# A change to a kernel

A Trainium2 kernel in raw Bass. Each change is traced through the code before it is run; then its result is given, and at the end why.

## The inputs

From the reference program:

~~~python
kernel_name = 'mk_early_fusion_d1_tok_img768_r4_b605f3'
~~~

The reference program's inputs, by name, type and shape:

~~~text
x: float32 [32, 3, 96, 96]
txt: float32 [32, 128, 192]
L0_tok_ln_gamma: float32 [3840]
L0_tok_ln_beta: float32 [3840]
L0_tok_W: float32 [192, 3840]
L0_tok_b: float32 [192]
L0_attn_w_key: float32 [512, 192]
L0_attn_w_value: float32 [512, 192]
L0_attn_w_query: float32 [512, 192]
L0_attn_w_gate: float32 [8, 192]
L0_attn_w_out: float32 [192, 512]
L0_ffn_norm_w: float32 [192]
L0_ffn_router_w: float32 [8, 192]
L0_ffn_gate_w: float32 [8, 384, 192]
L0_ffn_up_w: float32 [8, 384, 192]
L0_ffn_down_w: float32 [8, 192, 384]
~~~

## The kernel

This version passes the check below. Parts that the changes do not touch are left out, as marked.

~~~python
import itertools
from contextlib import ExitStack
import concourse.bass as bass
from concourse import mybir
ALU = mybir.AluOpType
ACT = mybir.ActivationFunctionType
AX = mybir.AxisListType
F32 = mybir.dt.float32
F32R = mybir.dt.float32r
BF16 = mybir.dt.bfloat16
I32 = mybir.dt.int32
U32 = mybir.dt.uint32
P = 128
B = 32
D = 192
DH = 96
GRID = 6
NPATCH = GRID * GRID
CH = 3
PARTS = 5
PFEAT = 16 * 16 * PARTS * CH
SEQ = 164
TQ = 4
TILES = SEQ // TQ
PTILES = NPATCH // TQ
CHUNK = 16
TEXT0 = 2 * CHUNK
HEAD_S = 3 * CHUNK
CT_TILES = CHUNK // TQ
CHUNKS = -(-SEQ // CHUNK)
NH = 8
DK = 64
SPAD = CHUNKS * CHUNK
NE = 8
DE = 384
FC = DE // P
REGION = TILES * P + P
SLOTS = TILES * 2 + NE - 1
# ... lines 39 to 44 left out
WRITE = 0.1
C_KEY, C_TOK = 0, CHUNKS
C_MASK = C_TOK + TILES
C_STAT = C_MASK + CHUNK
# ... lines 49 to 51 left out
C_PAD = C_DEST + TILES
# ... lines 53 to 55 left out
C_ONE = C_PICK + CHUNK
C_ALL = C_ONE + 2
WCOLS = 30
# ... lines 59 to 72 stand in the diff
class Steps:
    def __init__(self, eng, sem):
        self.eng, self.sem, self.base, self.n = eng, sem, 0, 0
# ... lines 76 to 83 left out
    def link(self, ins):
        self.mark(ins)
        self.wait()
def build(nc, pixels, bands, text, W, bias, attn_w, par, norm_w, router_w, gu_w, down_w, consts, out):
    with ExitStack() as ctx:
        ctx.enter_context(nc.allow_non_contiguous_dma("small transposed parameters"))
        base0 = nc.sbuf_base + (-nc.sbuf_base) % 64
        top = [base0]
        def at(name, shape, dt, offset):
            return nc.alloc_sbuf_tensor_at(name, shape, dt, offset=offset)
# ... lines 94 to 103 left out
        def sem(name):
            return ctx.enter_context(nc.semaphore(name))
        r_w = room(NE * 3 * 2 * DE * 4 + NE * FC * 2 * D * 4)
        r_hres = room(TILES * D * 4)
        r_kv = room(2 * 2 * CHUNKS * P * 4)
        r_gh = room(2 * 2 * NH * D * 4)
        imgT = at("imgT", [P, 8, 4, CH, P], F32, r_w)
        band = [at(f"band{i}", [P, CH, 16, 64], F32, r_w + 49152 + 12288 * i) for i in range(2)]
        wraw = at("wraw", [P, WCOLS, D], F32, r_gh)
        aw = at("aw", [P, 3584], F32, r_gh)
        wkT = aw[0:DH, 0:1024].rearrange("p (m f) -> p m f", m=2)
        wvT = aw[0:DH, 1024:2048].rearrange("p (m f) -> p m f", m=2)
        wq = aw[:, 2048:2816].rearrange("p (c d) -> p c d", d=D)
        woT = aw[:, 2816:3584].rearrange("p (c d) -> p c d", d=D)
        x0 = at("x0", [P, D], F32, r_gh + 14336)
        x0n = at("x0n", [P, D], F32, r_gh + 15104)
        x0T = at("x0T", [DH, 2, SPAD], F32, r_gh + 15872)
        sqjunk = at("sqjunk", [P, CH, 16, 32], BF16, r_gh + 17280 + 1536)
        k0T, v0T = (at(n, [P, 4, SPAD], F32, r_gh + 17280 + 2816 * i) for i, n in enumerate(("k0T", "v0T")))
        r_wd = r_w + NE * 3 * 2 * DE * 4
        wa = at("wa", [P, NE * 3 * 2 * DE], F32R, r_w)
# ... lines 125 to 131 stand in the diff
        biasr = at("biasr", [1, D], F32, r_kv + 20096)
        rowsb = at("rowsb", [2, 2, D], F32, r_kv + 20864)
        keysT = at("keysT", [DH, 2, CHUNKS, P], F32, r_kv)
        valsT = at("valsT", [DH, 2, CHUNKS, P], F32, r_kv + 2 * CHUNKS * P * 4)
        hres = at("hres", [P, TILES * D], F32, r_hres)
        sm = at("sm", [P, 512], F32, r_gh + 4096)
        arow = [at(f"arow{i}", [P, D], F32, r_gh + 6144 + 768 * i) for i in range(2)]
        crow = [at(f"crow{i}", [P, XC], F32, r_gh + 7680 + 800 * i) for i in range(2)]
        xfd = [at(f"xf{p}", [P, CT_TILES, DROW], F32, r_gh + 9280 + 3136 * p) for p in range(XBUF)]
        r_ffn = r_kv
        xh = [at(f"xh{i}", [P, 2 * P], F32R, r_ffn + 1024 * i) for i in range(2)]
        xl = [at(f"xl{i}", [P, 2 * P], F32R, r_ffn + 2048 + 1024 * i) for i in range(2)]
        sg = [at(f"sg{i}", [P, DE], F32, r_ffn + 4096 + 1536 * i) for i in range(2)]
        hh = [at(f"hh{i}", [P, DE], F32, r_ffn + 7168 + 1536 * i) for i in range(2)]
        hth = [at(f"hth{i}", [P, DE], F32R, r_ffn + 10240 + 1536 * i) for i in range(2)]
        htl = [at(f"htl{i}", [P, DE], F32R, r_ffn + 13312 + 1536 * i) for i in range(2)]
        ysb = [at(f"ysb{i}", [P, D], F32, r_ffn + 16384 + 768 * i) for i in range(2)]
        ylo = [at(f"ylo{i}", [P, D], F32, r_ffn + 17920 + 768 * i) for i in range(2)]
        yall = at("yall", [P, TILES * 2 * D], F32, r_w)
        r_fix = top[0]
        top[0] = r_gh
# ... lines 153 to 161 left out
        top[0] = r_fix
        cst = sb("cst", [P, C_ALL])
        ident = sb("ident", [P, P])
# ... lines 165 to 167 left out
        sumwb, constb = scb[:, 0, :], scb[:, 1, :]
        onesf = sb("onesf", [P, P])
        qpar = sb("qpar", [P, Q_ALL])
        wgR = qpar[0:DH, Q_GATE:Q_NORM].rearrange("p (m f) -> p m f", m=2)
        nwab = qpar[:, Q_NORM:Q_GB]
# ... lines 173 to 181 left out
        sd2 = sb("sd2", [P, 48])
# ... lines 183 to 191 left out
        rs = sb("rs", [P, CHUNKS, 2, 4])
# ... lines 193 to 201 left out
        xT = [at("xT0", [DH, 2, 512], F32, r_xT0), at("xT1", [DH, 2, 512], F32, r_gh)]
        tmp = [at(f"tmp{i}", [P, D], F32, r_xT0 + 2048 + 768 * i) for i in range(2)]
# ... lines 204 to 214 left out
        bank = [ctx.enter_context(nc.psum_tensor(f"bank{i}", [P, 512], F32)) for i in range(5)]
# ... lines 216 to 219 left out
        RK = 2 * AC
        s_attw, s_cst, s_par, s_bias, s_txt, s_x0 = (sem(n) for n in (
            "attn_weights_in", "consts_in", "params_in", "bias_in", "text_in", "batch0_in"))
# ... lines 223 to 230 stand in the diff
        s_wprep, s_row, s_rowm, s_spread, s_rowout = (sem(n) for n in (
            "patch_weights_ready", "row_mm", "rows_masked", "row_spread", "row_out"))
        s_router = sem("router_centred")
        s_sq = sem("squares")
        s_pat, s_patout, s_pv, s_psd = sem("patch_mm"), sem("patch_read"), sem("patch_var"), sem("patch_std")
        s_ptok = sem("patch_tokens")
        s_v0, s_sd0, s_x0n, s_x0t, s_x0T = (sem(n) for n in ("var0", "std0", "x0_norm", "x0T_mm", "x0T_out"))
# ... lines 238 to 245 stand in the diff
        s_rt, s_rows = sem("rows_mm"), sem("rows_out")
        s_o, s_h2, s_z, s_nu, s_ns, s_st0 = (sem(n) for n in (
            "attn_mm", "h2_ready", "router_sums", "state_mm", "state_ready", "state_zeroed"))
# ... lines 249 to 251 left out
        s_hi, s_lo, s_cnt = sem("expert_high"), sem("expert_low"), sem("counts_ready")
# ... lines 253 to 262 left out
        s_yg = [sem(f"results_in{i}") for i in range(-(-TILES // GROUP))]
        s_fin, s_out = sem("final_ready"), [sem("out_stored_sp"), sem("out_stored_act")]
        out_q = out.rearrange("b (n q) d -> q b n d", q=TQ)
        hres3 = hres.rearrange("p (n d) -> p n d", d=D)
        block = ctx.enter_context(nc.Block())
        def seat(h):
            return NH // 2 * (h % 2) + h // 2
        def wcol(dr):
            return 6 * (dr + 1) + (0, 0, 3, 6)[dr + 1]
# ... lines 272 to 284 left out
        def nt(c):
            return min(CT_TILES, TILES - CT_TILES * c)
        def scattered(c):
# ... lines 288 to 296 stand in the diff
                          ydram[2 * P * t:2 * P * (t + n), :].rearrange("(n p k) d -> p n (k d)", p=P, k=2)
                          ).then_inc(s_yg[t // GROUP], 16)
        def store_results(eng, side):
            for t in range(0, TILES, GROUP):
                n = min(GROUP, TILES - t)
                eng.wait_ge(s_fin, t + n)
                for q in (2 * side, 2 * side + 1):
                    eng.dma_start(out_q[q][:, t:t + n, :], hres3[32 * q:32 * q + 32, t:t + n, :]).then_inc(s_out[side], 16)
        @block.sync
        def _(sp):
            for i in range(2):
                sp.dma_start(wraw[:, 15 * i:15 * i + 15, :], W[:, 15 * i:15 * i + 15, :]).then_inc(s_wraw[i], 16)
            for i in range(2):
# ... lines 310 to 337 stand in the diff
                n = sp.value_load(cti[0:1, 1, e:e + 1], min_val=0, max_val=TILES * P)
                sp.dma_start(disp[bass.ds(n + e * REGION, P), :], zrow[:]).then_inc(s_zf, 16)
            sp.wait_ge(s_zf, 16 * (NE + 1))
            sp.wait_ge(s_tab, 1)
            for p in range(XBUF):
                for j in range(4):
                    n = len([c for c in range(p, CHUNKS, XBUF) if 4 * c + j < TILES])
                    sp.wait_ge(s_scat[p][j], 32 * n)
            def load_slot(s, b, first=False):
                if not first:
                    sp.wait_ge(s_xst, s - 1)
                    sp.wait_ge(s_dest, s - 1)
                row = sp.value_load(tab[0:1, 0, bass.ds(s, 1)], min_val=0, max_val=NE * REGION)
                sp.dma_start(xs[b][:, 0:D], disp[bass.ds(row, P), 0:D]).then_inc(s_xs[b], 16)
                sp.dma_start(xs[b][:, D:2 * P + 3], disp[bass.ds(row, P), D1:DROW]).then_inc(s_xs[b], 16)
            load_slot(0, 0, True)
            load_slot(1, 1, True)
            with sp.Fori(0, SLOTS // 2 - 1) as i:
# ... lines 356 to 359 left out
            for b in range(2):
                sp.wait_ge(s_ys[b], 16 * ((SLOTS + 1 - b) // 2))
# ... lines 362 to 364 left out
            for side in range(2):
                sp.wait_ge(s_out[side], 16 * 2 * -(-TILES // GROUP))
        @block.scalar
        def _(act):
# ... lines 369 to 375 left out
            def square(out, src, k):
                nc.scalar.activation(out, src, ACT.Square, accum_out=sc[:, k // 12, k % 12:k % 12 + 1]).then_inc(s_sq, 1)
                act.wait_ge(s_sq, next(square_n))
            def squares(p):
                i, j = p // 3, p % 3
                lines = (0, 1) if i == 0 else (i + 1,)
                if j == 0:
                    for b in lines:
                        act.wait_ge(s_band[b], 16)
                for b in lines:
# ... lines 386 to 391 stand in the diff
            def std_text(g):
                a, b = LN_GROUPS[g]
                act.wait_ge(s_v1, g + 1)
                nc.scalar.activation(std1[:, a:b], mvt[:, a:b, 1], ACT.Sqrt, bias=cst[:, C_EPS:C_EPS + 1]).then_inc(s_sd1, 1)
            def add_norm(g):
                act.wait_ge(s_r1, g + 1)
                for t in range(*LN_GROUPS[g]):
# ... lines 399 to 434 stand in the diff
                act.wait_ge(s_t, 2 * c + half + 1)
                if c >= 2:
                    act.wait_ge(s_nu, c - 1)
                w = P * min(2, nt(c) - 2 * half)
                nc.scalar.copy(xT[c % 2][:, :, 256 * half:256 * half + w],
                               bank[1][0:DH, :].rearrange("p (m s) -> p m s", m=2)[:, :, 0:w]).then_inc(s_xT, 1)
            for g in range(2):
                act.wait_ge(s_kv, 2 * NH + NH + g - 1)
                nc.scalar.copy(keysT[:, :, 0:3, 64 * g:64 * g + 64],
                               bank[4 + g][0:DH, 0:384].rearrange("p (m c s) -> p m c s", m=2, c=3)).then_inc(s_kvout, 1)
            xT_out(0, 0)
            xT_out(0, 1)
            def rows(c):
# ... lines 448 to 450 left out
                nc.scalar.activation(crow[c % 2][:], bank[7][:, D:D + XC], ACT.Copy,
                                     scale=kgate[:, c:c + 1]).then_inc(s_rows, 1)
                nc.scalar.copy(arow[c % 2][:], bank[7][:, 0:D]).then_inc(s_rows, 1)
# ... lines 454 to 457 left out
            def std2(c):
                act.wait_ge(s_v2, c + 1)
                v = mv2[:, 0:nt(c), 1]
                nc.scalar.activation(sq[:, 0, 0:nt(c)], v, ACT.Sqrt, bias=cst[:, C_EPS:C_EPS + 1])
                nc.scalar.activation(sq[:, 1, 0:nt(c)], v, ACT.Sqrt, scale=1.0 + RMS_EPS,
                                     bias=cst[:, C_EPS + 1:C_EPS + 2]).then_inc(s_sd2, 1)
            def norm2(c):
                act.wait_ge(s_s2, c + 1)
                n, x = nt(c), c % XBUF
                if c >= XBUF:
                    for j in range(n):
                        act.wait_ge(s_scat[x][j], scattered(c))
                nc.scalar.copy(xfd[x][:, 0:n, D + 1:DROW],
                               cst[:, C_DEST + 4 * c:C_DEST + 4 * c + n].unsqueeze(2).to_broadcast([P, n, 2]))
                nc.scalar.copy(xfd[x][:, 0:n, D], idxf[:, 8 * c:8 * c + 2 * n].rearrange("p (j k) -> p j k", k=2)[:, :, 0])
                for j in range(n):
                    nc.scalar.activation(xfd[c % XBUF][:, j, 0:D], hres3[:, 4 * c + j, :], ACT.Identity,
                                         scale=rs[:, c, 1, j:j + 1], bias=bb[:, c, 1, j:j + 1]).then_inc(s_xf, 1)
            def add_norm2(c):
                for j in range(nt(c)):
# ... lines 478 to 499 stand in the diff
            for c in range(CHUNKS):
                if c + 1 < CHUNKS:
                    xT_out(c + 1, 0)
                for n in turn_units(2 * c):
# ... lines 504 to 510 stand in the diff
                for n in turn_units(2 * c + 1):
                    high(n)
                if c + 2 < CHUNKS:
                    rows(c + 2)
# ... lines 515 to 520 stand in the diff
                if "x" in parts:
                    act.wait_ge(s_xst, k + 3)
                    nc.scalar.copy(xh[b][:], bank[5][:, 0:2 * P]).then_inc(s_xh, 1)
                if "s" in parts:
                    act.wait_ge(s_gu, k + 2)
                    nc.scalar.activation(sg[1 - b][:], bank[2 * (1 - b)][:, 0:DE], ACT.Silu).then_inc(s_sg, 1)
                if "h" in parts:
                    act.wait_ge(s_ht, k + 1)
                    nc.scalar.copy(hth[b][:], bank[4][:, 0:DE]).then_inc(s_hth, 1)
                if "t" in parts:
# ... lines 531 to 534 left out
                    nc.scalar.copy(ylo[o][:], bank[6 + o][:, D:2 * D]).then_inc(s_ylo, 1)
# ... lines 536 to 538 left out
            for g in range(GROUP, TILES, 2 * GROUP):
                load_results(act, g)
            act.wait_ge(s_w, 1)
            nc.scalar.activation(top8[:, 0:8 * TILES], top8[:, 0:8 * TILES], ACT.Exp).then_inc(s_exp, 1)
            store_results(act, 1)
        @block.gpsimd
        def _(pool):
            pool.memset(onesf[:], 1.0).then_inc(s_pool, 1)
            pool.memset(ident[:], 0.0).then_inc(s_pool, 1)
# ... lines 548 to 578 left out
        def _(pe):
# ... lines 580 to 587 left out
            def patch(p):
                i, j = p // 3, p % 3
                if p == 0:
                    pe.wait_ge(s_wprep, 1)
# ... lines 592 to 602 stand in the diff
            pe.wait_ge(s_rowm, 1)
            pe.matmul(bank[4][:, 0:2 * D], onesf[0:2, :], rowsb[:].rearrange("p k d -> p (k d)"), start=True, stop=True
                      ).then_inc(s_spread, 1)
            pe.wait_ge(s_cons, 1)
            pe.wait_ge(s_router, 1)
# ... lines 608 to 620 stand in the diff
                return ins
            def values_of(h, m, which):
                o = 64 * (h % 2)
                return ((wq, k0T), (woT, v0T))[which][0][o:o + 64, h // 2, DH * m:DH * m + DH]
# ... lines 625 to 631 stand in the diff
                    for o in range(2):
                        ins = pe.matmul(bank[4 + 2 * (hp % 2) + o][0:DH, w * m:w * m + w], values_of(2 * hp + o, m, which),
                                        (k0T, v0T)[which][64 * o:64 * o + 64, hp, TEXT0:SPAD], start=True, stop=True)
                        if m:
                            ins.then_inc(s_kv, 1)
            def head_kv(which, hp):
                for m in range(2):
                    for o in range(2):
                        ins = pe.matmul(bank[4 + 2 * which + o][0:DH, 192 * m:192 * m + 192].rearrange(
                                            "p (c f) -> p c f", c=3)[:, :, CHUNK * hp:CHUNK * hp + CHUNK],
                                        values_of(2 * hp + o, m, which), (k0T, v0T)[which][64 * o:64 * o + 64, hp, 0:HEAD_S],
# ... lines 643 to 660 stand in the diff
                pe.matmul(bank[2][0:DH, o[0]:o[1]], onesf[:, 0:DH], selr[:, 1].rearrange("p n q -> p (n q)"),
                          start=True, stop=False)
                for n in range(PTILES):
# ... lines 664 to 678 stand in the diff
            for which in range(2):
                pe.wait_ge((s_k0head, s_v0head)[which], 1)
                for hp in range(4):
                    head_kv(which, hp)
            def turn(c, half):
                tiles = range(4 * c + 2 * half, 4 * c + min(nt(c), 2 * half + 2))
                pe.wait_ge(s_h1, 32 + min(9, tiles[-1] + 1))
                if c or half:
                    pe.wait_ge(s_xT, 2 * c + half)
                for jj, t in enumerate(tiles):
                    for m in range(2):
                        ins = pe.transpose(bank[1][0:DH, 256 * m + P * jj:256 * m + P * jj + P],
                                           hres3[:, t, DH * m:DH * m + DH], ident[:])
                ins.then_inc(s_t, 1)
            def rows(c):
                if c:
                    pe.wait_ge(s_rows, 2 * c)
                for k in range(4):
                    pe.transpose(bank[7][:, DH * k:DH * k + DH], (keysT, valsT)[k // 2][:, k % 2, c, :], ident[0:DH, 0:DH])
                for m in range(2):
                    ins = pe.matmul(bank[7][:, 2 * D:2 * D + NE], valsT[:, m, c, :], rwsc[:, m, :],
                                    start=(m == 0), stop=(m == 1))
                ins.then_inc(s_rt, 1)
            def scores(c):
# ... lines 703 to 706 left out
                for m in range(2):
                    ins = pe.matmul(bank[0][:, 0:w], keysT[:, m, c, :], xT[c % 2][:, m, 0:w], start=(m == 0), stop=(m == 1))
# ... lines 709 to 721 left out
            def state(c):
                pe.wait_ge(s_ns, c + 1)
                for m in range(2):
                    ins = pe.matmul(bank[4][0:DH, XC * m:XC * m + XC], arow[c % 2][:, DH * m:DH * m + DH], crow[c % 2][:],
                                    start=False, stop=True, skip_group_check=True)
                ins.then_inc(s_nu, 1)
# ... lines 728 to 734 stand in the diff
            pe.wait_ge(s_st0, 1)
            for c in range(CHUNKS):
                if c + 1 < CHUNKS:
# ... lines 738 to 773 left out
            pe.wait_ge(s_lo, UNITS)
# ... lines 775 to 780 left out
            def step(k, b, parts="xght"):
# ... lines 782 to 788 left out
                if "g" in parts:
# ... lines 790 to 792 left out
                    for which in range(2):
                        high, low, rest = (wa[:, bass.ds(e * (6 * DE) + 2 * DE * r + DE * which, DE)] for r in range(3))
                        acc = bank[2 * o + which][:, 0:DE]
# ... lines 796 to 808 left out
                if "t" in parts:
# ... lines 810 to 812 left out
                    for c in range(FC):
                        both = bass.ds(e * (FC * 2 * D) + c * 2 * D, 2 * D)
                        high = bass.ds(e * (FC * 2 * D) + c * 2 * D, D)
# ... lines 816 to 826 left out
        def _(v):
# ... lines 828 to 831 left out
            for dr in range(-1, 3):
                if dr in (-1, 1):
                    v.wait_ge(s_wraw[(dr + 1) // 2], 16)
# ... lines 835 to 851 left out
            v.tensor_tensor(rowsb[:], bank[4][0:2, 0:D].unsqueeze(1).to_broadcast([2, 2, D]),
                            ident[0:2, 0:2].unsqueeze(2).to_broadcast([2, 2, D]), ALU.mult).then_inc(s_rowm, 1)
            v.wait_ge(s_rw8, 32)
            st.link(v.tensor_tensor(rw8[:], rw8[:], nw8[:], ALU.mult))
            st.link(v.tensor_reduce(rwm[:], rw8[:], AX.X, ALU.add))
            st.link(v.tensor_scalar(rwm[:], rwm[:], 1.0 / D, None, ALU.mult))
            v.tensor_scalar(rw8[:], rw8[:], rwm[:], None, ALU.subtract).then_inc(s_router, 1)
# ... lines 859 to 862 left out
            st.mark(v.memset(rs[:], 1.0))
# ... lines 864 to 867 left out
            v.memset(x0T[:], 0.0).then_inc(s_zpad, 1)
            st.wait()
            v.wait_ge(s_spread, 2)
            st.mark(v.tensor_copy(scb[:].rearrange("p k d -> p (k d)"), bank[4][:, 0:2 * D]))
            router = bank[7][0:DH, 0:2 * NE].rearrange("p (m e) -> p m e", m=2)
            for i in range(2):
# ... lines 874 to 883 stand in the diff
                st.link(v.tensor_reduce(var, sc[:, j, 3 * i + 1:3 * i + 5], AX.X, ALU.add))
                st.link(v.tensor_tensor(q, mean, mean, ALU.mult))
                st.link(v.tensor_scalar(var, var, 1.0 / PFEAT, LN_EPS, ALU.mult, ALU.add))
                v.tensor_tensor(sd2[:, 16 + p:17 + p], var, q, ALU.subtract).then_inc(s_pv, 1)
# ... lines 888 to 901 stand in the diff
                for t in tiles:
                    st.mark(v.bn_stats(stats[:, t - at, :], hres3[:, t, :]))
                st.wait_apart()
                for t in tiles:
                    ins = v.bn_aggr(mvt[:, t, :], stats[:, t - at, :])
                return ins
            def stats1(g):
                a, b = LN_GROUPS[g]
                if g == 0:
                    v.wait_ge(s_txt, 16)
                bn1(range(a, b), a).then_inc(s_v1, 1)
            def scale1(g):
# ... lines 914 to 916 left out
                st.mark(v.reciprocal(rstd1[:, a:b], std1[:, a:b]))
                st.link(v.tensor_scalar(den1[:, a:b], std1[:, a:b], 1.0, None, ALU.add))
                st.mark(v.tensor_scalar(a1[:, a:b], rstd1[:, a:b], 1.0, None, ALU.add))
                v.scalar_tensor_tensor(out=b1[:, a:b], in0=mvt[:, a:b, 0], scalar=-1.0, in1=rstd1[:, a:b],
# ... lines 921 to 928 stand in the diff
                    scale1(p - 1)
                if p == 4:
# ... lines 931 to 934 left out
                    v.wait_ge(s_attw, 16)
                    st.link(v.tensor_reduce(wqm[:], wq, AX.X, ALU.add))
                    st.link(v.tensor_scalar(wqm[:], wqm[:], 1.0 / D, None, ALU.mult))
                    v.tensor_tensor(wq, wq, wqm[:].unsqueeze(2).to_broadcast([P, 4, D]), ALU.subtract).then_inc(s_wqc, 1)
                if p == 5:
                    v.wait_ge(s_sd0, 1)
# ... lines 941 to 976 stand in the diff
            v.tensor_tensor(kgate[:], kgate[:], cst[:, C_KEY:C_KEY + CHUNKS], ALU.mult).then_inc(s_kgr, 1)
            for g in range(2):
                v.wait_ge(s_kv, 3 * NH + NH + g - 1)
                v.tensor_copy(valsT[:, :, 0:3, 64 * g:64 * g + 64],
                              bank[6 + g][0:DH, 0:384].rearrange("p (m c s) -> p m c s", m=2, c=3)).then_inc(s_vvout, 1)
            v.wait_ge(s_kvout, NH + 2)
            v.memset(bank[4][0:DH, 0:2 * XC], 0.0).then_inc(s_st0, 1)
            st.wait()
            def mask(c):
                w = P * nt(c)
                v.wait_ge(s_sc, c + 1)
                v.tensor_tensor(sm[:, 0:w].rearrange("p (t b) -> p t b", b=B),
                                bank[0][:, 0:w].rearrange("p (t b) -> p t b", b=B),
                                cst[:, C_MASK:C_MASK + TQ * nt(c)].unsqueeze(2).to_broadcast([P, TQ * nt(c), B]),
                                ALU.mult).then_inc(s_sm, 1)
            def residual(c):
                for j in range(nt(c)):
# ... lines 994 to 996 left out
                    v.scalar_tensor_tensor(out=hres3[:, n, :], in0=pair4[:, j // 2, j % 2, 0:D], scalar=aD[:, n:n + 1],
                                           in1=hres3[:, n, :], op0=ALU.mult, op1=ALU.add).then_inc(s_h2, 1)
# ... lines 999 to 1013 left out
            def picks(c):
# ... lines 1015 to 1034 left out
                v.tensor_tensor_scan(ecs[:].rearrange("p e j -> p (e j)"), smask[:].rearrange("p e j -> p (e j)"),
                                     eb[:].rearrange("p e j -> p (e j)"), 0.0, ALU.mult, ALU.add).then_inc(s_e, 1)
                v.wait_ge(s_e, c + 1)
            def places(c):
# ... lines 1039 to 1042 left out
                st.link(v.tensor_tensor(ohm[:, 0:16 * n].rearrange("p (j k e) -> p j k e", k=2, e=NE),
                                        oh[:, 0:16 * n].rearrange("p (j k e) -> p j k e", k=2, e=NE),
                                        bank[6][:, RK:RK + NE * n].rearrange("p (e j) -> p j e", e=NE).unsqueeze(2)
                                        .to_broadcast([P, n, 2, NE]), ALU.mult))
# ... lines 1047 to 1050 left out
                v.scalar_tensor_tensor(out=posu[x][:, 0:2 * n], in0=fi, scalar=float(REGION), in1=rk,
                                       op0=ALU.mult, op1=ALU.add).then_inc(s_pos, 1)
            def scale2(c):
                n = nt(c)
                v.wait_ge(s_sd2, c + 1)
                st.link(v.reciprocal(rs[:, c, :, 0:n], sq[:, :, 0:n]))
                st.mark(v.tensor_scalar(a2[:, c, 0:n], rs[:, c, 0, 0:n], 1.0, None, ALU.add))
# ... lines 1058 to 1079 stand in the diff
                    low(n)
                residual(c)
                sums(c)
# ... lines 1083 to 1087 left out
                for n in turn_units(2 * c + 1):
                    low(n)
# ... lines 1090 to 1116 left out
            def step(k, b, parts="xght"):
                if "x" in parts:
# ... lines 1119 to 1124 left out
                    v.tensor_tensor(xl[b][:], bank[5][:, 0:2 * P], xh[b][:].bitcast(F32), ALU.subtract).then_inc(s_xlo, 1)
                if "g" in parts:
                    o = 1 - b
                    v.wait_ge(s_sg, k + 2)
                    v.tensor_tensor(hh[o][:], sg[o][:], bank[2 * o + 1][:, 0:DE], ALU.mult).then_inc(s_hh, 1)
                if "h" in parts:
                    v.wait_ge(s_hth, k + 1)
                    v.tensor_tensor(htl[b][:], bank[4][:, 0:DE], hth[b][:].bitcast(F32), ALU.subtract).then_inc(s_htl, 1)
# ... lines 1133 to 1143 left out
            v.tensor_tensor(t3, t3, esum[:].unsqueeze(2).to_broadcast([P, TILES, 8]), ALU.subtract).then_inc(s_w, 1)
# ... lines 1145 to 1149 left out
            v.wait_ge(s_upd, TILES)
# ... lines 1151 to 1168 left out
def shape_constants():
# ... lines 1170 to 1179 left out
    for k in range(24):
        dr, s = k // 6 - 1, k // 3 % 2
# ... lines 1182 to 1206 left out
        for dr in range(-1, 3):
# ... lines 1208 to 1257 left out
~~~

## The check

Each version is built for the chip and then run in the instruction-level simulator with its race detector on. The run must end, and the outputs must be finite and agree with the reference within bounds. A version can fail by a data race, a semaphore race, a deadlock, NaN or inf, wrong values, a read of memory that it has not written, or a refusal by the build. The simulator fills memory that was never written with NaN and refuses most reads of bytes that still belong to an earlier tile. The race detector takes semaphore waits and drains, with what follows from them, as order. Queue order serves between TensorE's matmuls and transposes, except in the row-tile case below; on another engine it does not order a compute instruction's write after an earlier compute instruction's read, whatever the distance. It also counts as data races, when nothing orders them, two engines on one PSUM bank and 32-partition quadrant, reads included; two matmuls from different row tiles of one tiling mode into one bank and quadrant; and two Pool instructions in which different Q7 cores both read or both write the same 16 partitions, the cores being counted from each operand's start partition. A wait on an engine's compute instruction covers its earlier compute instructions. Most reads of SBUF or PSUM bytes last written under another tensor's name are refused, padding included.

## Change 1, to the kernel above

~~~diff
--- before.py
+++ after.py
@@ -59,14 +59,16 @@
 Q_GATE, Q_NORM, Q_GB = 0, 2 * P, 2 * P + 2
 Q_ALL = Q_GB + 2 * WCOLS
 EARLY = (0, 1, 2, 5, 6)
+LATE = (3, 4, 7, 8)
 DROW = D + 3
 TOKENS = B * SEQ
 GROUP = 4
 XC = D + NE
 AC = XC + NE
 DOWN_UNITS = 4
-UNITS = DOWN_UNITS + 3 * NE
-RING = 3
+UNITS = DOWN_UNITS + 2 * NE
+PATCH_BANK = (0, 1, 5, 6)
+PROJ_BANK = (4, 7, 2, 3)
 LN_GROUPS = ((9, 17), (17, 25), (25, 33), (33, 41), (0, 9))
 XBUF = 3
 TURNS = 2 * CHUNKS
@@ -125,7 +127,7 @@
         wa5 = wa[:].rearrange("p (e r w f) -> p e r w f", e=NE, r=3, w=2)
         wd = at("wd", [P, NE * FC * 2 * D], F32R, r_wd)
         wd4 = wd[:].rearrange("p (g h d) -> p g h d", h=2, d=D)
-        ring = [at(f"ring{i}", [P, DE], F32, r_gh + 18688 + 1536 * i) for i in range(RING)]
+        rest = at("rest", [P, 2, DE], F32R, r_gh + 18688)
         wcT = at("wcT", [P, 24, 193], F32, r_kv)
         rw8 = at("rw8", [NE, D], F32, r_kv + 18560)
         nw8 = at("nw8", [NE, D], F32, r_kv + 19328)
@@ -223,8 +225,7 @@
         s_wraw = [sem(f"patch_weights_in{i}") for i in range(2)]
         s_img = [sem(f"pixels_in{i}") for i in range(4)]
         s_band = [sem(f"band_in{i}") for i in range(4)]
-        s_rawd, s_rawm = sem("raw_down_in"), [sem(f"raw_main_in{e}") for e in range(NE)]
-        s_rawr = [sem(f"raw_rest_in{i}") for i in range(RING)]
+        s_rawd, s_rawe = sem("raw_down_in"), [sem(f"raw_expert_in{e}") for e in range(NE)]
         s_pool = sem("pool_steps")
         s_dve, s_act = sem("dve_steps"), sem("act_steps")
         s_cons = sem("pool_constants")
@@ -238,8 +239,8 @@
         s_wqc, s_rw8, s_h1, s_zpad = sem("queries_centred"), sem("router_in"), sem("text_normed"), sem("pads_zeroed")
         s_rsel, s_pick, s_head = sem("selection_ready"), sem("selection_mm"), sem("selection_out")
         s_k0, s_k0out, s_k0head, s_v0head = (sem(n) for n in ("projection_mm", "projection_out", "key_head_out", "value_head_out"))
-        s_kv, s_kvout, s_vvout, s_g8, s_g8out, s_gs, s_kgr = (sem(n) for n in (
-            "kv_mm", "keys_out", "vals_out", "gate_mm", "gate_out", "gate_picked", "gate_ready"))
+        s_kv, s_kvout, s_vtout, s_vvout, s_g8, s_g8out, s_gs, s_kgr = (sem(n) for n in (
+            "kv_mm", "keys_out", "vals_text_out", "vals_out", "gate_mm", "gate_out", "gate_picked", "gate_ready"))
         s_v1, s_sd1, s_r1 = sem("var1"), sem("std1"), sem("rstd1")
         s_t, s_xT = sem("xT_mm"), sem("xT_out")
         s_sc, s_sm = sem("scores_mm"), sem("scores_masked")
@@ -288,9 +289,10 @@
             return 32 * (c // XBUF)
         def unit(n):
             k = n - DOWN_UNITS
-            return None if k < 0 else (k // 3, k % 3)
+            return None if k < 0 else (k // 2, k % 2)
         def turn_units(t):
-            return range(t * UNITS // TURNS, (t + 1) * UNITS // TURNS)
+            n = UNITS - DOWN_UNITS
+            return range(DOWN_UNITS + t * n // TURNS, DOWN_UNITS + (t + 1) * n // TURNS)
         def load_results(eng, t):
             n = min(GROUP, TILES - t)
             eng.dma_start(yall[:, 2 * D * t:2 * D * (t + n)].rearrange("p (n w) -> p n w", n=n),
@@ -310,28 +312,30 @@
                 sp.dma_start(imgT[:, 2 * i:2 * i + 2], pixels[:, 2 * i:2 * i + 2]).then_inc(s_img[i], 16)
             for i in range(2):
                 sp.dma_start(band[i][:], bands[:, i]).then_inc(s_band[i], 16)
+            sp.dma_start(hres3[:, PTILES:TILES, :], text).then_inc(s_txt, 16)
             sp.dma_start(imgT[:, 4:6], pixels[:, 4:6]).then_inc(s_img[2], 16)
-            sp.dma_start(hres3[:, PTILES:TILES, :], text).then_inc(s_txt, 16)
             sp.wait_ge(s_wprep, 1)
             sp.wait_ge(s_row, 1)
             for q in range(TQ):
                 sp.dma_start(x0[32 * q:32 * q + 32, :], text[32 * q]).then_inc(s_x0, 16)
+            sp.dma_start(aw[:], attn_w).then_inc(s_attw, 16)
+            sp.wait_ge(s_sq, 12)
+            sp.dma_start(band[0][:], bands[:, 2]).then_inc(s_band[2], 16)
             sp.dma_start(imgT[:, 6:8], pixels[:, 6:8]).then_inc(s_img[3], 16)
-            sp.dma_start(aw[:], attn_w).then_inc(s_attw, 16)
-            for i in range(2):
-                sp.wait_ge(s_sq, 12 + 9 * i)
-                sp.dma_start(band[i][:], bands[:, 2 + i]).then_inc(s_band[2 + i], 16)
+            sp.dma_start(wd4[:, :, 1, :].bitcast(F32), down_w).then_inc(s_rawd, 16)
+            def load_expert(e):
+                sp.dma_start(wa5[:, e, 1].bitcast(F32), gu_w[0:P, e]).then_inc(s_rawe[e], 16)
+                for half in range(2):
+                    sp.dma_start(wa5[64 * half:64 * half + 64, e, 2].bitcast(F32), gu_w[P:D, e]).then_inc(s_rawe[e], 16)
+            sp.wait_ge(s_sq, 21)
+            sp.dma_start(band[1][:], bands[:, 3]).then_inc(s_band[3], 16)
+            sp.wait_ge(s_pat, 6)
+            for e in range(2):
+                load_expert(e)
+            sp.wait_ge(s_pat, PTILES)
             sp.wait_ge(s_sq, 30)
-            sp.wait_ge(s_pat, PTILES)
-            sp.dma_start(wd4[:, :, 1, :].bitcast(F32), down_w).then_inc(s_rawd, 16)
-            for e in range(NE):
-                sp.dma_start(wa5[:, e, 1].bitcast(F32), gu_w[0:P, e]).then_inc(s_rawm[e], 16)
-            sp.wait_ge(s_kv, 4 * NH)
-            for r in range(2 * NE):
-                if r >= RING:
-                    sp.wait_ge(s_lo, DOWN_UNITS + 3 * ((r - RING) // 2) + (r - RING) % 2 + 2)
-                for half in range(2):
-                    sp.dma_start(ring[r % RING][64 * half:64 * half + 64, :], gu_w[P:D, r // 2, r % 2]).then_inc(s_rawr[r % RING], 16)
+            for e in range(2, NE):
+                load_expert(e)
             sp.dma_start(disp[NE * REGION:NE * REGION + P, :], zrow[:]).then_inc(s_zf, 16)
             sp.wait_ge(s_cnt, 1)
             for e in range(NE):
@@ -386,6 +390,29 @@
                     square(sqjunk[:], band[b % 2][:, :, :, 16 * j:16 * j + 32], 12 * j + 3 * b + 1)
                 square(sqjunk[:, :, 0:8, 0:16], band[i % 2][:, :, 8:16, 16 * j + 8:16 * j + 24], 12 * j + 3 * i + 2)
                 square(sqjunk[:, :, 0:8, 0:16], band[(i + 1) % 2][:, :, 0:8, 16 * j + 8:16 * j + 24], 12 * j + 3 * i + 3)
+            def projection(n):
+                act.wait_ge(s_k0, n + 1)
+                to = (k0T, v0T)[n // 2]
+                nc.scalar.copy(to[:, 2 * (n % 2):2 * (n % 2) + 2, TEXT0:SPAD],
+                               bank[PROJ_BANK[n]][:, 0:2 * (SPAD - TEXT0)].rearrange("p (k s) -> p k s", k=2)).then_inc(s_k0out, 1)
+            def high(n):
+                if unit(n) is None:
+                    if n == 0:
+                        act.wait_ge(s_rawd, 16)
+                    g = slice(6 * n, 6 * n + 6)
+                    ins = nc.scalar.copy(wd4[:, g, 0, :], wd4[:, g, 1, :].bitcast(F32))
+                else:
+                    e, k = unit(n)
+                    if k == 0:
+                        act.wait_ge(s_rawe[e], 48)
+                        ins = nc.scalar.activation(wa5[:, e, 0], wa5[:, e, 1].bitcast(F32), ACT.Copy, scale=nwab[:, 0:1])
+                    else:
+                        if e:
+                            act.wait_ge(s_lo, n - 1)
+                        nc.scalar.activation(rest[64:P], wa5[64:P, e, 2].bitcast(F32), ACT.Copy, scale=nwab[64:P, 1:2])
+                        both = wa5[0:64, e, 2]
+                        ins = nc.scalar.activation(both, both.bitcast(F32), ACT.Copy, scale=nwab[0:64, 1:2])
+                ins.then_inc(s_hi, 1)
             act.wait_ge(s_wprep, 1)
             act.wait_ge(s_row, 1)
             squares(0)
@@ -399,36 +426,36 @@
                     nc.scalar.activation(hres3[:, t, :], hres3[:, t, :], ACT.Identity, scale=a1[:, t:t + 1],
                                          bias=b1[:, t:t + 1]).then_inc(s_h1, 1)
             for p in range(9):
+                act.wait_ge(s_pv, p + 1)
+                nc.scalar.activation(sd2[:, p:p + 1], sd2[:, 16 + p:17 + p], ACT.Sqrt).then_inc(s_psd, 1)
                 if p + 1 < 9:
                     squares(p + 1)
-                act.wait_ge(s_pv, p + 1)
-                nc.scalar.activation(sd2[:, p:p + 1], sd2[:, 16 + p:17 + p], ACT.Sqrt).then_inc(s_psd, 1)
                 if p < 4:
                     std_text(p)
                 if 0 < p < 5:
                     add_norm(p - 1)
-                if p == 5:
+                if p == 4:
                     act.wait_ge(s_v0, 1)
                     nc.scalar.activation(sx[:, 0:1], mv0[:, 1:2], ACT.Sqrt, bias=cst[:, C_EPS:C_EPS + 1]).then_inc(s_sd0, 1)
-            def projection(n):
-                act.wait_ge(s_k0, n + 1)
-                to = (k0T, v0T)[n // 2]
-                nc.scalar.copy(to[:, 2 * (n % 2):2 * (n % 2) + 2, TEXT0:SPAD],
-                               bank[4 + n][:, 0:2 * (SPAD - TEXT0)].rearrange("p (k s) -> p k s", k=2)).then_inc(s_k0out, 1)
-            def keys(h):
+                if p in (5, 6):
+                    for n in (2 * p - 10, 2 * p - 9):
+                        high(n)
+                if p == 7:
+                    for n in range(4):
+                        projection(n)
+            def text_out(to, h, done):
+                nc.scalar.copy(to[:, :, 2:CHUNKS, CHUNK * seat(h):CHUNK * seat(h) + CHUNK],
+                               bank[4 + h % 4][0:DH, 0:2 * (SPAD - TEXT0)].rearrange("p (m c s) -> p m c s", m=2, s=CHUNK)
+                               ).then_inc(done, 1)
+            for h in range(NH):
                 act.wait_ge(s_kv, h + 1)
-                nc.scalar.copy(keysT[:, :, 2:CHUNKS, CHUNK * seat(h):CHUNK * seat(h) + CHUNK],
-                               bank[4 + h % 4][0:DH, 0:2 * (SPAD - TEXT0)].rearrange("p (m c s) -> p m c s", m=2, s=CHUNK)
-                               ).then_inc(s_kvout, 1)
-            for n in range(4):
-                projection(n)
+                text_out(keysT, h, s_kvout)
             std_text(4)
             for h in range(NH):
-                keys(h)
+                act.wait_ge(s_kv, NH + h + 1)
+                text_out(valsT, h, s_vtout)
             act.wait_ge(s_pick, 1)
             add_norm(4)
-            act.wait_ge(s_k0, 5)
-            nc.scalar.copy(k0T[:, :, 0:HEAD_S], bank[4][:, 0:4 * HEAD_S].rearrange("p (k s) -> p k s", k=4)).then_inc(s_k0head, 1)
             act.wait_ge(s_gs, 1)
             nc.scalar.activation(kgate[:], gsum[:], ACT.Sigmoid).then_inc(s_g8out, 1)
             def xT_out(c, half):
@@ -478,22 +505,6 @@
                     t = hres3[:, 4 * c + j, :]
                     nc.scalar.activation(t, t, ACT.Identity, scale=a2[:, c, j:j + 1],
                                          bias=bb[:, c, 0, j:j + 1]).then_inc(s_upd, 1)
-            def high(n):
-                if unit(n) is None:
-                    if n == 0:
-                        act.wait_ge(s_rawd, 16)
-                    g = slice(6 * n, 6 * n + 6)
-                    ins = nc.scalar.copy(wd4[:, g, 0, :], wd4[:, g, 1, :].bitcast(F32))
-                else:
-                    e, k = unit(n)
-                    if k == 0:
-                        act.wait_ge(s_rawm[e], 16)
-                        ins = nc.scalar.activation(wa5[:, e, 0], wa5[:, e, 1].bitcast(F32), ACT.Copy, scale=nwab[:, 0:1])
-                    else:
-                        r = 2 * e + k - 1
-                        act.wait_ge(s_rawr[r % RING], 32 * (r // RING + 1))
-                        ins = nc.scalar.activation(wa5[:, e, 2, k - 1], ring[r % RING][:], ACT.Copy, scale=nwab[:, 1:2])
-                ins.then_inc(s_hi, 1)
             act.wait_ge(s_kgr, 1)
             rows(0)
             rows(1)
@@ -504,7 +515,7 @@
                     high(n)
                 if c + 1 < CHUNKS and nt(c + 1) > 2:
                     xT_out(c + 1, 1)
-                if c:
+                if c > 1:
                     norm2(c - 1)
                 if c + 1 < CHUNKS:
                     state_out(c + 1)
@@ -515,6 +526,8 @@
                 if c:
                     add_norm2(c - 1)
                 std2(c)
+                if c == 0:
+                    norm2(0)
             norm2(CHUNKS - 1)
             add_norm2(CHUNKS - 1)
             def step(k, b, parts="xsht"):
@@ -592,11 +605,11 @@
                     pe.wait_ge(s_img[0], 16)
                 if j == 0:
                     pe.wait_ge(s_img[i + 1], 16)
-                if p >= 2:
-                    pe.wait_ge(s_patout, p - 1)
+                if p >= 4:
+                    pe.wait_ge(s_patout, p - 3)
                 for k in range(24):
                     dr, s, c = k // 6, k // 3 % 2, k % 3
-                    ins = pe.matmul(bank[p % 2][:, 0:193], imgT[:, 2 * i + dr, j + s, c, :], wcT[:, k, :],
+                    ins = pe.matmul(bank[PATCH_BANK[p % 4]][:, 0:193], imgT[:, 2 * i + dr, j + s, c, :], wcT[:, k, :],
                                     start=(k == 0), stop=(k == 23))
                 ins.then_inc(s_pat, 1)
             patch(0)
@@ -608,13 +621,6 @@
             for m in range(2):
                 ins = pe.transpose(bank[7][0:DH, NE * m:NE * m + NE], rw8[:, DH * m:DH * m + DH], ident[0:NE, 0:NE])
             ins.then_inc(s_spread, 1)
-            for p in range(1, 8):
-                patch(p)
-            pe.wait_ge(s_x0n, 1)
-            for m in range(2):
-                ins = pe.transpose(bank[2][0:DH, P * m:P * m + P], x0n[:, DH * m:DH * m + DH], ident[:])
-            ins.then_inc(s_x0t, 1)
-            patch(8)
             def project(dst, w, hp, a, b):
                 for m in range(2):
                     ins = pe.matmul(dst, w[:, m, P * hp:P * hp + P], x0T[:, m, a:b], start=(m == 0), stop=(m == 1))
@@ -625,7 +631,7 @@
             def text_kv(which, hp):
                 w = SPAD - TEXT0
                 if hp >= 2:
-                    pe.wait_ge((s_kvout, s_vvout)[which], 2 * hp - 2)
+                    pe.wait_ge((s_kvout, s_vtout)[which], 2 * hp - 2)
                 elif which:
                     pe.wait_ge(s_kvout, 2 * hp + 6)
                 for m in range(2):
@@ -643,18 +649,27 @@
                                         start=True, stop=True)
                         if m:
                             ins.then_inc(s_kv, 1)
+            for p in range(1, 7):
+                patch(p)
+            pe.wait_ge(s_x0n, 1)
+            for m in range(2):
+                ins = pe.transpose(bank[2][0:DH, P * m:P * m + P], x0n[:, DH * m:DH * m + DH], ident[:])
+            ins.then_inc(s_x0t, 1)
+            patch(7)
             pe.wait_ge(s_attw, 16)
             pe.wait_ge(s_x0T, 1)
             for n in range(4):
                 w = SPAD - TEXT0
                 for k in range(2):
-                    ins = project(bank[4 + n][:, w * k:w * k + w], (wkT, wvT)[n // 2], 2 * (n % 2) + k, TEXT0, SPAD)
+                    ins = project(bank[PROJ_BANK[n]][:, w * k:w * k + w], (wkT, wvT)[n // 2], 2 * (n % 2) + k, TEXT0, SPAD)
                 ins.then_inc(s_k0, 1)
+            patch(8)
+            pe.wait_ge(s_patout, 8)
             pe.wait_ge(s_wqc, 1)
-            for hp in range(4):
-                if hp < 2:
-                    pe.wait_ge(s_k0out, 2 * hp + 2)
-                text_kv(0, hp)
+            pe.wait_ge(s_k0out, 4)
+            for which in range(2):
+                for hp in range(4):
+                    text_kv(which, hp)
             pe.wait_ge(s_rsel, 1)
             for m in range(2):
                 o = (NPATCH * m, NPATCH * m + NPATCH)
@@ -664,15 +679,12 @@
                     ins = pe.matmul(bank[2][0:DH, o[0] + TQ * n:o[0] + TQ * n + TQ], hres3[:, n, DH * m:DH * m + DH],
                                     selr[:, 0, n, :], start=False, stop=(n == PTILES - 1))
             ins.then_inc(s_pick, 1)
-            for hp in range(4):
-                if hp == 2:
-                    pe.wait_ge(s_head, 1)
-                    for m in range(2):
-                        ins = pe.matmul(bank[3][:, 0:SPAD], wgR[:, m, :], x0T[:, m, :], start=(m == 0), stop=(m == 1))
-                    ins.then_inc(s_g8, 1)
-                text_kv(1, hp)
+            pe.wait_ge(s_head, 1)
+            for m in range(2):
+                ins = pe.matmul(bank[3][:, 0:SPAD], wgR[:, m, :], x0T[:, m, :], start=(m == 0), stop=(m == 1))
+            ins.then_inc(s_g8, 1)
             for which in range(2):
-                pe.wait_ge(s_vvout, 6 + 2 * which)
+                pe.wait_ge(s_vtout, 6 + 2 * which)
                 for hp in range(4):
                     ins = project(bank[4 + 2 * which][:, HEAD_S * hp:HEAD_S * hp + HEAD_S], (wkT, wvT)[which], hp, 0, HEAD_S)
                 ins.then_inc(s_k0, 1)
@@ -728,7 +740,7 @@
             turn(0, 0)
             turn(0, 1)
             pe.wait_ge(s_kvout, NH + 2)
-            pe.wait_ge(s_vvout, NH + 2)
+            pe.wait_ge(s_vvout, 2)
             rows(0)
             scores(0)
             rows(1)
@@ -874,10 +886,10 @@
                 st.mark(v.tensor_copy(nst[i][:, :, XC:AC], router))
             v.tensor_copy(rwsc[:], router).then_inc(s_ns, 1)
             st.link(v.tensor_copy(zrow[:, D + 1:DROW], cst[:, C_PAD:C_PAD + 2]))
+            mean, var, q, rs_ = (sd2[:, 25 + k:26 + k] for k in range(4))
             def patch_out(p):
                 i, j = p // 3, p % 3
-                acc = bank[p % 2]
-                mean, var, q, rs = (sd2[:, 25 + k:26 + k] for k in range(4))
+                acc = bank[PATCH_BANK[p % 4]]
                 v.wait_ge(s_pat, p + 1)
                 v.wait_ge(s_sq, 4 * min(p + 1, 3) + 3 * max(0, p - 2))
                 st.mark(v.tensor_scalar(mean, acc[:, D:D + 1], -1.0 / PFEAT, None, ALU.mult))
@@ -888,14 +900,17 @@
                 t = tmp[p % 2]
                 v.scalar_tensor_tensor(out=t[:], in0=sumwb, scalar=mean, in1=acc[:, 0:D],
                                        op0=ALU.mult, op1=ALU.add).then_inc(s_patout, 1)
+            def patch_norm(p):
+                i, j = p // 3, p % 3
+                t = tmp[p % 2]
                 v.wait_ge(s_patout, p + 1)
                 v.wait_ge(s_psd, p + 1)
-                st.link(v.reciprocal(rs, sd2[:, p:p + 1]))
+                st.link(v.reciprocal(rs_, sd2[:, p:p + 1]))
                 for q4 in range(4):
                     tt = GRID * (3 * (q4 // 2) + i) + 3 * (q4 % 2) + j
                     a, o = 32 * q4, 32 * (tt % TQ)
                     ins = v.scalar_tensor_tensor(out=hres3[o:o + 32, tt // TQ, :], in0=t[a:a + 32, :],
-                                                 scalar=rs[a:a + 32, :], in1=constb[a:a + 32, :],
+                                                 scalar=rs_[a:a + 32, :], in1=constb[a:a + 32, :],
                                                  op0=ALU.mult, op1=ALU.add)
                 ins.then_inc(s_ptok, 1)
             def bn1(tiles, at):
@@ -921,8 +936,21 @@
                                        op0=ALU.mult, op1=ALU.mult).then_inc(s_r1, 1)
                 st.link(v.reciprocal(den1[:, a:b], den1[:, a:b]))
                 st.mark(v.tensor_tensor(aD[:, a:b], den1[:, a:b], cst[:, C_TOK + a:C_TOK + b], ALU.mult))
+            def low(n):
+                v.wait_ge(s_hi, n + 1)
+                if unit(n) is None:
+                    raw = wd4[:, 6 * n:6 * n + 6, 1, :]
+                    ins = v.tensor_tensor(raw, raw.bitcast(F32), wd4[:, 6 * n:6 * n + 6, 0, :].bitcast(F32), ALU.subtract)
+                else:
+                    e, k = unit(n)
+                    a, raw, top = (0, wa5[:, e, 1], wa5[:, e, 0]) if k == 0 else (64, wa5[64:P, e, 2], rest[64:P])
+                    ins = v.scalar_tensor_tensor(out=raw, in0=raw.bitcast(F32), scalar=nwab[a:P, k:k + 1],
+                                                 in1=top.bitcast(F32), op0=ALU.mult, op1=ALU.subtract)
+                ins.then_inc(s_lo, 1)
             for p in range(9):
                 patch_out(p)
+                if p:
+                    patch_norm(p - 1)
                 if p < 4:
                     stats1(p)
                 if 0 < p < 5:
@@ -941,36 +969,33 @@
                     st.link(v.reciprocal(sx[:, 2:3], sx[:, 0:1]))
                     v.wait_ge(s_v0, 1)
                     v.tensor_scalar(x0n[:], x0[:], mv0[:, 0:1], sx[:, 2:3], ALU.subtract, ALU.mult).then_inc(s_x0n, 1)
+                if p in (5, 6):
+                    for n in (2 * p - 10, 2 * p - 9):
+                        low(n)
+                if p == 6:
                     v.wait_ge(s_ptok, 6)
                     st.mark(bn1(EARLY, 0))
-                if p == 7:
                     v.wait_ge(s_x0t, 1)
                     v.wait_ge(s_zpad, 1)
                     v.tensor_copy(x0T[:, :, NPATCH:SEQ].rearrange("p m (n q) -> p m q n", q=TQ),
                                   bank[2][0:DH, 0:2 * P].rearrange("p (m q n) -> p m q n", m=2, q=TQ)).then_inc(s_x0T, 1)
+            patch_norm(8)
             v.wait_ge(s_ptok, PTILES)
             st.wait()
-            bn1([t for t in range(PTILES) if t not in EARLY], 0).then_inc(s_v1, 1)
+            bn1(LATE, 0).then_inc(s_v1, 1)
             scale1(4)
             v.wait_ge(s_r1, 5)
             sel = cst[:, C_SEL:C_SEL + TQ].unsqueeze(1).to_broadcast([P, PTILES, TQ])
             st.mark(v.tensor_tensor(selr[:, 0], sel, rstd1[:, 0:PTILES].unsqueeze(2).to_broadcast([P, PTILES, TQ]), ALU.mult))
             v.tensor_tensor(selr[:, 1], sel, b1[:, 0:PTILES].unsqueeze(2).to_broadcast([P, PTILES, TQ]), ALU.mult).then_inc(s_rsel, 1)
-            def vals(h):
-                v.wait_ge(s_kv, NH + h + 1)
-                v.tensor_copy(valsT[:, :, 2:CHUNKS, CHUNK * seat(h):CHUNK * seat(h) + CHUNK],
-                              bank[4 + h % 4][0:DH, 0:2 * (SPAD - TEXT0)].rearrange("p (m c s) -> p m c s", m=2, s=CHUNK)
-                              ).then_inc(s_vvout, 1)
             v.wait_ge(s_pick, 1)
             v.tensor_copy(x0T[:, :, 0:NPATCH], bank[2][0:DH, 0:2 * NPATCH].rearrange("p (m s) -> p m s", m=2)).then_inc(s_head, 1)
-            for h in range(4):
-                vals(h)
             v.wait_ge(s_g8, 1)
             st.link(v.tensor_tensor(gpick[:], bank[3][:, 0:SPAD].rearrange("p (c s) -> p c s", s=CHUNK),
                                     cst[:, C_PICK:C_PICK + CHUNK].unsqueeze(1).to_broadcast([P, CHUNKS, CHUNK]), ALU.mult))
             v.tensor_reduce(gsum[:], gpick[:], AX.X, ALU.add).then_inc(s_gs, 1)
-            for h in range(4, NH):
-                vals(h)
+            v.wait_ge(s_k0, 5)
+            v.tensor_copy(k0T[:, :, 0:HEAD_S], bank[4][:, 0:4 * HEAD_S].rearrange("p (k s) -> p k s", k=4)).then_inc(s_k0head, 1)
             v.wait_ge(s_k0, 6)
             v.tensor_copy(v0T[:, :, 0:HEAD_S], bank[6][:, 0:4 * HEAD_S].rearrange("p (k s) -> p k s", k=4)).then_inc(s_v0head, 1)
             v.wait_ge(s_g8out, 1)
@@ -1058,22 +1083,6 @@
                 v.scalar_tensor_tensor(out=bb[:, c, :, 0:n], in0=mv2[:, 0:n, 0].unsqueeze(1).to_broadcast([P, 2, n]),
                                        scalar=-1.0, in1=rs[:, c, :, 0:n], op0=ALU.mult, op1=ALU.mult).then_inc(s_s2, 1)
                 v.wait_ge(s_s2, c + 1)
-            def low(n):
-                v.wait_ge(s_hi, n + 1)
-                if unit(n) is None:
-                    raw = wd4[:, 6 * n:6 * n + 6, 1, :]
-                    ins = v.tensor_tensor(raw, raw.bitcast(F32), wd4[:, 6 * n:6 * n + 6, 0, :].bitcast(F32), ALU.subtract)
-                else:
-                    e, k = unit(n)
-                    if k == 0:
-                        raw = wa5[:, e, 1]
-                        ins = v.scalar_tensor_tensor(out=raw, in0=raw.bitcast(F32), scalar=nwab[:, 0:1],
-                                                     in1=wa5[:, e, 0].bitcast(F32), op0=ALU.mult, op1=ALU.subtract)
-                    else:
-                        both = wa5[64:P, e, 2, k - 1, :]
-                        ins = v.scalar_tensor_tensor(out=both, in0=ring[(2 * e + k - 1) % RING][64:P, :], scalar=nwab[64:P, 1:2],
-                                                     in1=both.bitcast(F32), op0=ALU.mult, op1=ALU.subtract)
-                ins.then_inc(s_lo, 1)
             mask(0)
             for c in range(CHUNKS):
                 for n in turn_units(2 * c):
~~~

### Trace

1. Hunks in order.
- Constants: UNITS becomes 20; PATCH_BANK (0,1,5,6) and PROJ_BANK (4,7,2,3) are new.
- `ring` gives way to `rest` at r_gh+18688; `s_rawe[e]` and `s_vtout` are new.
- `unit` and `turn_units` are re-cut. SP loads are reordered; down and expert loads come early, without the `s_kv` and `s_lo` waits.
- ACT: `high`, `projection`, psd order, value text copies, `norm2(0)`.
- PE: four patch banks, text projections before patch 8, pick and gate after all text products.
- DVE: patch_out/patch_norm split, `low` early, k0T head copy, values copies removed.

2. Space in r_w. wa is 8·3·2·384·4 = 73728 B and wd follows it. imgT fills 0..49152; the bands fill 49152..73728. Does the early `down_w` load hit either? `wd` starts at 73728, so no. An expert is 9216 B, so experts 0 and 1 fill 0..18432, which is imgT rows 0..2 (6144 B each). They load after `sp.wait_ge(s_pat, 6)`; patches 6..8 read rows 4..7 only. Experts 2..7 wait `s_pat` 9 and `s_sq` 30. Squares count 12, 21, 30, so band[0] is reloaded after 12 and band[1] after 21, both after their last readers.

3. Expert semaphore. Each expert issues three DMAs on its own semaphore, and ACT waits 48. The Trainium skill's DMA page states that a partial count says nothing about landed data; 48 is the full total. Shapes: `wa5[64h:64h+64, e, 2]` is [64,2,384], matching `gu_w[P:D, e]`.

4. Values in high/low. Slot 2 gets scaled high parts in partitions 0:64. `rest[64:P]` holds the rounded high of the upper copy, and `low` writes raw·nw − rest into 64:P. This is the old content. Both DVE SBUF inputs start at partition 64. The `s_hi` increment sits on the second activation and covers the first. Reuse of `rest`: for n = 7 the wait is `s_lo` 6, i.e. low(5) done, the previous reader. Last: n = 19 waits 18, low(17).

5. turn_units: 16 units over 22 turns. Turn 0 is empty, turn 1 gives n=4, turn 2 n=5, turn 21 n=19. Units 0..3 run at p=5,6. All 20 are covered, matching `s_lo, UNITS`. Units two apart lie at least two turns apart, so the `rest` wait looks back to an earlier turn.

6. Does `rest` (18688..21760) trample k0T/v0T (17280..22912)? It is first written in turn 2. By then ACT has passed `s_xT`-side work and `s_kgr`, and the `s_nu`/rows chain follows head_kv in PE order; ACT's wait inside rows is left out, but `crow` reads bank 7 after `s_rt`-counted transposes. At iteration 1, `xT_out(2, 0)` also waits `s_t` 5 and `s_nu` 1, both incremented after all head_kv. That covers it from printed lines. xfd ends at 9280+2·3136+3120 = 18672, just below.

7. sqjunk (18816..21888) overlaps k0T/v0T as well. `projection` runs at ACT p=7 after squares(8), and each square waits on `s_sq`. Ordered.

8. Patch banks. Patch 4 reuses bank 0 and waits `s_patout` 1; patch 8 waits 5. The increment is on the last reader of acc. Projections use banks 4,7,2,3: the DVE reads of 4 and 7 (scb, router) and of 2 (x0T copy) precede `s_x0T`, which PE waits. Before text_kv, PE waits `s_patout` 8 (banks 5,6 read) and `s_k0out` 4 (4,7 read).

9. text_kv: key hp=2,3 waits `s_kvout` 2,4; value hp=0,1 waits 6,8; value hp=2,3 waits `s_vtout` 2,4. Each frees exactly the pair it writes. The head projection into bank 4 waits 6 and into bank 6 waits 8. Pick into bank 2 and gate into bank 3 follow `s_k0out` 4.

10. tmp and mean on DVE. patch_norm(p-2) reads tmp[p%2] in iteration p-1, and patch_out(p) rewrites it. Queue order would not serve, but patch_out has `st.link` waits before its final write, covering earlier reads. mean: the STT of patch_out(p) reads it, then patch_norm(p-1)'s `st.link(v.reciprocal(rs_...))` waits on a later instruction. At p=0 no patch_norm runs; stats1(0) has `st.wait_apart()` after marked bn_stats. Its body is left out, but it must order those later stats before bn_aggr, which covers the STT. rs_ is separated by links.

11. EARLY at p=6: patches 0..5 give tokens 0..11 and 18..29, so tiles 0,1,2,5,6 are complete. `s_ptok` 6 is met since patch_norm(5) has just run. LATE is the complement.

12. Deadlock walk. ACT p=4 waits `s_v0` from DVE p=4; DVE p=5 waits `s_sd0`; PE waits `s_x0n` after patch 6; DVE p=6 waits `s_x0t` and first needs `s_pat` 7 and `s_sq` 24 (squares(6), ACT p=5). low(0,1) needs high after squares(6), whose band 3 load needs only `s_sq` 21. ACT p=7 waits `s_k0` 4, which needs `s_x0T` from DVE p=6 and patch 7. DVE patch_norm(7) needs `s_psd` 8, issued before squares(8). Then patch 8, `s_pv` 9, `s_psd` 9, patch_norm(8), `s_v1` 5, std_text(4), value copies, `s_pick`, head, gate, `s_gs`, `s_k0` 5 and 6, heads. No cycle.

13. Overlapping writes: valsT chunk 2 is written by ACT text and then DVE head. DVE waits `s_kv` 31, which follows PE's `s_vtout` 8. k0T columns 32..47: ACT, then DVE after `s_k0` 5, after PE's text reads. keysT/valsT overlay wcT; ACT's first write waits `s_kv` 1, after patch 8 in PE order. `s_vvout` 2 matches two DVE copies.

14. zrow: SP lost `s_kv` 32. `s_pat` 9 follows `s_patout` 5 from DVE after the zrow copy, so the DMA stays ordered.

15. norm2(0) now waits `s_s2` 1 at the end of ACT iteration 0. scale2(0)'s call site is left out. It would hang only if it sat behind low(5) of turn 2; std2(0) is already issued before, and scale2 needs nothing later from ACT. Unresolved by print, not counted as a fault.

16. Weighing: no fault is found. The riskiest new access is the ACT write of `rest` over k0T/v0T, closed by `act.wait_ge(s_nu, c - 1)` and `s_t` in xT_out(2, 0). The residual doubt is the placement of scale2(0). The forecast is a pass.

Verdict before the run: it passes the check (chance of passing: 82 in 100).

### Result

The version failed with a data race.

~~~text
RaceCondition: Single-core race (core 0)
WRITE(sd2_119) without proper synchronization with prior op READ(sd2_119) which is DVE instruction #239, but this WRITE is only synchronized with DVE instructions through #238.
Prior Instruction I-3509 : DVE TensorScalarPtr wait:S[dve_steps]>=139 out=[dt.float32@hres_70_set+252480:[[7872, 32], [1, 192]]] in=[dt.float32@tmp1_141_set:[[192, 32], [1, 192]], dt.float32@sd2_119_set+28:[[48, 32], [1, 1]], dt.float32@scb_108_set+192:[[384, 32], [1, 192]]] op0=AluOpType.mult reverse0=False op1=AluOpType.add reverse1=False apply_transpose=False is_tensor_scalar_addr=False is_scalar_tensor_tensor=True is_tensor_tensor_scan=False negate_second_output=False 
Current Instruction I-3515 : DVE Reciprocal wait:S[patch_std]>=9 out=[dt.float32@sd2_119_set+28:[[48, 128], [1, 1]]] in=[dt.float32@sd2_119_set+8:[[48, 128], [1, 1]]]  update:S[dve_steps]++1
~~~

## Trying a fix

The earlier read is DVE's #239, I-3509: a patch token write that reads `rs_` (`sd2` column 28) and `tmp1`. Its output offset 252480 = 32·7872 + 3·192 is partition 32, tile 3: token 13, the first of the four in `patch_norm(7)`. The write is I-3515, the reciprocal of column 8 in `patch_norm(8)`. In the loop, the `st.link` waits of `patch_out` part two norms. The added `patch_norm(8)` after the loop directly follows `patch_norm(7)`; its waits on `s_patout` 9 and `s_psd` 9 count work issued before those four reads, so #239 stays uncovered, against step 10. A repair can wait for the reads: `s_ptok` 8 sits on the fourth and covers all. `mean` and `tmp` have links or `s_ptok` waits at every other printed reuse.

~~~diff
--- before.py
+++ after.py
@@ -980,4 +980,5 @@
                     v.tensor_copy(x0T[:, :, NPATCH:SEQ].rearrange("p m (n q) -> p m q n", q=TQ),
                                   bank[2][0:DH, 0:2 * P].rearrange("p (m q n) -> p m q n", m=2, q=TQ)).then_inc(s_x0T, 1)
+            v.wait_ge(s_ptok, PTILES - 1)
             patch_norm(8)
             v.wait_ge(s_ptok, PTILES)
~~~

The increment to `s_ptok` 8 belongs to the last write of `patch_norm(7)`, already issued by DVE, so the wait ends and orders all four reads before the reciprocal. No count or space changes. The remaining risk lies behind the first fault: the earlier `norm2(0)`, whose partner `scale2(0)` is called in left-out lines, and the reuse of `rest`. The printed order supports the reuse, so a pass is likely. Chance of passing: 84 in 100.

The patched version passed the check.

The pass confirms that a wait on the last read of `patch_norm(7)` removes the reported race; the patched version was not run on a chip. It cures the fault, giving up only the start of the last reciprocal ahead of those reads; `v.wait_ge(s_ptok, p)` inside `patch_norm` would serve too. "links or `s_ptok` waits at every other printed reuse" is false: between trips 0 and 1, `mean` rests on `st.wait_apart()`, whose body is left out.

## Why change 1 failed

By the check's rule, queue order on the Vector engine does not order a write after an earlier read, at any distance; a wait or a drain must cover the last reader. Before the change the reciprocal and its four readers were the tail of `patch_out`, and the next call's links on `var` and `q` came before its own reciprocal.

On a chip, by the Trainium skill's model of held Vector instructions, the reciprocal starts in quadrant 0 after a reader whose first input starts at partition 96, so it waits for all earlier Vector instructions. Likely only the checker objects; not run on a chip.

The trace in hindsight. Step 10 went wrong. It raised the right kind of question for `tmp` and `mean`, then closed the last buffer with "rs_ is separated by links." That was checked only for the trips inside the loop. The added call after the loop was not run by hand, though the printed code shows that at p = 8 none of the later `if p` branches applies. The link inside `patch_norm` comes after the reciprocal, too late to protect the bytes it writes. In the failing version the only `s_ptok` wait before `patch_norm(8)` is the one for 6 at p = 6; the wait for `PTILES` comes after it.

Step 12 listed `s_psd` 9 and `patch_norm(8)` for deadlock only and did not ask what that wait covers. The counts recounted in steps 2, 5, 6 and 11 hold. Step 15's doubt was not a fault: the patched version leaves that order unchanged and passes.

To carry over. When a loop body is split and its second half delayed by one trip, run the epilogue call beside the last in-loop call. For each scratch column it rewrites, find a wait or a drain before the write that covers the previous call's last read: the increment waited for sits on that read or on a later compute instruction of its engine, or follows from one that does.
